# A change to a kernel

A Trainium2 kernel in raw Bass. Each change is traced through the code before it is run; then its result is given, and at the end why.

## The inputs

The reference program's inputs, by name, type and shape:

~~~text
L0_attn_x: float32 [4, 512, 256]
L0_attn_wq_codes: float32 [256, 2048]
L0_attn_wq_scales: float32 [8, 2048]
L0_attn_bq: float32 [2048]
L0_attn_wk_codes: float32 [256, 2048]
L0_attn_wk_scales: float32 [8, 2048]
L0_attn_bk: float32 [2048]
L0_attn_wv_codes: float32 [256, 2048]
L0_attn_wv_scales: float32 [8, 2048]
L0_attn_bv: float32 [2048]
L0_attn_wo_codes: float32 [2048, 256]
L0_attn_wo_scales: float32 [64, 256]
L0_attn_bo: float32 [256]
L0_ffn_W: float32 [256, 256]
L0_ffn_gate_w: float32 [8, 256]
L0_ffn_A: float32 [8, 16, 256]
L0_ffn_B: float32 [8, 256, 16]
L0_c: float32 [4, 256]
L0_wmod: float32 [256, 1536]
~~~

## The kernel

This version passes the check below. Parts that the changes do not touch are left out, as marked.

~~~python
import concourse.bass as bass
from concourse import mybir
from contextlib import ExitStack
def kernel_body(
    nc: bass.Bass,
    x: bass.AP,
    wq_codes: bass.AP,
    wq_scales: bass.AP,
    bq: bass.AP,
    wk_codes: bass.AP,
    wk_scales: bass.AP,
    bk: bass.AP,
# ... lines 13 to 25 left out
):
# ... lines 27 to 31 left out
    B, S, D = x.shape
# ... lines 33 to 35 left out
    PAIRS = FEAT // (2 * HD)
    PW = 2 * HD
    DC = D // P
    QT = S // P
# ... lines 40 to 42 left out
    SPP = SPB * B
# ... lines 44 to 53 left out
    with ExitStack() as ctx:
# ... lines 55 to 67 left out
        y_acc = sb("y_acc", [P, NT, D])
# ... lines 69 to 132 left out
        agT = sb("agT", [P, DC, ER + EXP])
        gate_rows_out = (ga_bo[0:B, 1], agT[:, :, :].rearrange("p c n -> p (c n)")[0:B, 0:D])
        bT = stage[:, 6, O:2 * O]
        w_gb = [v.rearrange("p (c o) -> p c o", c=DC) for v in (stage[:, 0], u[:, 2], u[:, 3], stage[:, 3])]
        b_gb = [stage[:, 4 + b // 2, (b % 2) * O:(b % 2 + 1) * O] for b in range(B)]
        h2T_a = pB[:, 0].rearrange("p g i k q -> p (g i k q)").rearrange("p (b c s) -> p b c s", b=2, c=DC)
        h2T_b = prob[:, :, :].rearrange("p (b c) s -> p b c s", c=DC)
        h2T_0 = z[:, 0].rearrange("p t d -> p (t d)").rearrange("p (c s) -> p c s", c=DC)
        z_2 = h2T_a[:, 0].rearrange("p c (t d) -> p (c t) d", d=D)
        h2T = [h2T_0, h2T_a[:, 1], h2T_b[:, 0], h2T_b[:, 1]]
        def chunks(v):
            return v.rearrange("p t d -> p (t d)").rearrange("p (c s) -> p c s", c=DC)
        h32 = [u[:, 0:2], u[:, 2:4], chunks(y_acc[:, (B - 1) * QT:B * QT]),
               router_space[:, :, :, :].rearrange("p h t f -> p h (t f)")]
        def halves_of(v):
            return v.rearrange("p t d -> p (t d)").rearrange("p (i s) -> p i s", s=S)
        from_x, from_z = halves_of(x_nat[:, :, :]), z[:, :, :, :].rearrange("p j t d -> p (j t d)").rearrange("p (i s) -> p i s", s=S)
# ... lines 150 to 157 stand in the diff
            return v[:, at]
        def t_lo(pb, i):
            _, v, at = T_AT[pb][i]
            return v[:, at]
        def t_hi(pb, i):
            _, v, at = T_AT[pb][i]
            return v[:, at + 1]
        def s_sum(m, i):
            return codes[m][:, (i - 1) // 2, ((i - 1) % 2) * HD:((i - 1) % 2 + 1) * HD]
        HEADS = (0, 1, 1, 0, 0, 1, 1, 0)
        GROUPS = ((0, 1, 2), (3,))
        GT = 3 * QT
        iota8 = sb("iota8", [P, GT, EXP])
        scratch = router_space[:, :, :, :].rearrange("p h t f -> p (h t f)")
        masked, cand, hot1, hot2 = (scratch[:, i * GT * EXP:(i + 1) * GT * EXP].rearrange("p (t e) -> p t e", e=EXP)
                                    for i in range(4))
# ... lines 174 to 183 left out
        y_end = [score_ps[2], o_ps[0]]
# ... lines 185 to 221 left out
        p_land = [[sem(f"p_land_{par}_{h}") for h in range(2)] for par in ("even", "odd")]
        o_mm, o_hi_ok, o_ok = sem("o_mm"), sem("o_hi_ok"), sem("o_ok")
        y_mm, y_ok = sem("y_mm"), sem("y_ok")
        yg_ok = [sem(f"yg_ok{b}") for b in range(B)]
        x1_ok, z2_tr, z2_ev = (sem(n) for n in ("x1_ok", "z2_tr", "z2_ev"))
# ... lines 227 to 232 left out
        t_subbed, t_high, t_ok = sem("t_subbed"), sem("t_high"), sem("t_ok")
# ... lines 234 to 274 left out
        def turned_quarter(par, i, t=None):
            a, k = 2 * (i // 2), 2 * (i % 2)
            return (pT32 if t is None else t)[:, par, a:a + 2, k:k + 2].rearrange("p a k i q -> p a k (i q)")
# ... lines 278 to 283 left out
        def turned(par, kt, t=None):
            return (pT32 if t is None else t)[:, par, :, kt].rearrange("p a i q -> p a (i q)")
# ... lines 286 to 326 left out
        def _(sp):
# ... lines 328 to 344 left out
            def pair(p, first=False, last=False):
                for s in range(SPP - 1 if last else SPP):
                    n = SPP * p + s
                    par = s % 2
                    sp.wait_ge(pB_ok, QT * (n + 1))
                    for a in range(G):
                        for g in range(G):
                            sp.dma_start(flat(pT32[32 * g:32 * (g + 1), par, a]),
                                         flat(pB[32 * a:32 * (a + 1), par, g])).then_inc(p_land[par][a // 2], 16)
# ... lines 354 to 356 left out
            pair(PAIRS - 1, last=True)
# ... lines 358 to 363 left out
        def _(pool):
# ... lines 365 to 375 left out
            def inverse_std(i):
                pool.wait_ge(ln_var, i + 1)
                if i > 0:
                    pool.tensor_tensor(mv[:, i % B, :, 0], mv[:, i % B, :, 0], minus_one[:, :].to_broadcast([P, QT]),
                                       ALU.mult).then_inc(neg_ok, 1)
                pool.tensor_tensor(rstd[:, i % B], var_eps[:, i % B], minus_half[:, :].to_broadcast([P, QT]),
                                   ALU.pow).then_inc(ln_rstd, 1)
                if i > 0:
                    pool.wait_ge(ln_rstd, i + 1)
                    pool.wait_ge(neg_ok, i)
                    pool.tensor_tensor(shift[:, i % B], rstd[:, i % B], mv[:, i % B, :, 0], ALU.mult).then_inc(shift_ok, 1)
            def product(m, p):
                if isinstance(p, int) and p == 0:
                    pool.wait_ge(ld_w_first[m], LDW_FIRST)
                else:
                    pool.wait_ge(ld_w[m], LDW * p)
                if m == "q":
                    pool.wait_ge(wq_scaled, p)
                pool.tensor_tensor(w32[m][:, :, :], codes[m][:, :, :], scales[m][:, :, :], ALU.mult).then_inc(w_prod[m], 1)
            def parts(m, p, j):
                if m == "v":
                    cut, done = (slice(None), slice(None), slice(None)), p
                elif m == "o":
# ... lines 399 to 405 left out
            def input_lo(b):
                for c in range(DC):
                    if b == 1 and c == 0:
                        pool.wait_ge(h_hi, 2)
                    elif b == 1:
# ... lines 411 to 415 left out
            def block_sums(m, p):
                w = w32[m]
                a11, a12, a21, a22 = w[:, 0, 0:HD], w[:, 1, 0:HD], w[:, 0, HD:PW], w[:, 1, HD:PW]
                pool.wait_ge(w_prod[m], p + 1)
                pool.tensor_tensor(s_sum(m, 1), a21, a22, ALU.add).then_inc(s_summed, 1)
                pool.tensor_tensor(s_sum(m, 3), a11, a21, ALU.subtract).then_inc(s_summed, 1)
                pool.wait_ge(s_summed, summed(m, p, 2))
                pool.tensor_tensor(s_sum(m, 2), s_sum(m, 1), a11, ALU.subtract).then_inc(s_summed, 1)
                pool.wait_ge(s_summed, summed(m, p, 3))
                pool.tensor_tensor(s_sum(m, 4), a12, s_sum(m, 2), ALU.subtract).then_inc(s_summed, 1)
# ... lines 426 to 432 left out
            def parts_s23(m, p):
                i = "qk".index(m)
                pool.wait_ge(s_summed, summed(m, p, 4))
                value = codes[m].rearrange("p c n -> p (c n)")[:, HD:3 * HD].rearrange("p (i n) -> p i n", n=HD)
                both_parts(m, parts_of(m, p) + 2, value, s_hi[:, i, 0:2], s_lo[:, i, 0:2], ones[:, 0:1].to_broadcast([P, 2, HD]))
            def parts_22(m, p):
                cut = (slice(None), 1, slice(HD, PW))
                both_parts(m, parts_of(m, p) + 3, w32[m][cut], w_hi[m][cut], w_lo[m][cut], one[:, 0:1].to_broadcast([P, HD]))
            def parts_s1(m, p):
                cut = (slice(None), 0, slice(HD, PW))
                both_parts(m, parts_of(m, p) + 4, s_sum(m, 1), w_hi[m][cut], w_lo[m][cut], one[:, 0:1].to_broadcast([P, HD]))
            def parts_s4(m, p):
                i = "qk".index(m)
                both_parts(m, parts_of(m, p) + 5, s_sum(m, 4), s_hi[:, i, 2], s_lo[:, i, 2], one[:, 0:1].to_broadcast([P, HD]))
            def mixed_low(m, src, count):
                pool.wait_ge(mix_hi, mixes(m, count))
# ... lines 449 to 460 stand in the diff
            def prob_low_by_tile(n):
                for kt in range(QT):
                    pool.wait_ge(p_hi_ok, QT * n + kt + 1)
                    pool.tensor_tensor(turned(n % 2, kt, pT_lo), turned(n % 2, kt), by_group(pT_hi, kt).bitcast(f32),
                                       ALU.subtract).then_inc(p_lo_ok, 1)
            inverse_std(0)
            parts("k", 0, 0)
            parts("q", 0, 0)
            parts("q", 0, 1)
            inverse_std(1)
            parts("v", 0, 0)
            parts("k", 0, 1)
            def gate(b):
                pool.wait_ge(y_ok, QT * (SPP * (PAIRS - 1) + SPB * (b + 1)))
                pool.wait_ge(ld_ga, 16)
                pool.tensor_tensor(y_acc[:, b * QT:(b + 1) * QT], y_acc[:, b * QT:(b + 1) * QT],
                                   ga_row[:, b:b + 1].to_broadcast([P, QT, D]), ALU.mult).then_inc(yg_ok[b], 1)
            def add_gated_bo(b):
                pool.wait_ge(ld_ga, 16)
                pool.wait_ge(bo_ok, 1)
                pool.wait_ge(ld_x[b], 16 * 2)
                if b:
                    pool.wait_ge(xb_ok[b - 1], 1)
                pool.tensor_tensor(ga_bo[:, 1], ga_row[:, b], bo_row, ALU.mult).then_inc(ga_bo_ok, 1)
                pool.wait_ge(ga_bo_ok, b + 1)
                pool.tensor_tensor(x_nat[:, b * QT:(b + 1) * QT], x_nat[:, b * QT:(b + 1) * QT],
                                   ga_bo[:, 1:2].to_broadcast([P, QT, D]), ALU.add).then_inc(xb_ok[b], 1)
            def times_gb(b):
                pool.wait_ge(ffn_ev, 2)
                pool.wait_ge(ld_gb, 16)
                pool.tensor_tensor(w_gb[b], wT[:, :, :], gb_row[:, b:b + 1].to_broadcast([P, DC, O]), ALU.mult).then_inc(wg_ok[b], 1)
                pool.tensor_tensor(b_gb[b], bT[:, :], gb_row[:, b], ALU.mult).then_inc(wg_ok[b], 1)
            def first_pair():
                for s in range(SPP):
                    if s == 0:
                        product("o", 0)
                    elif s < 3:
                        if s == 1:
                            input_lo(1)
                        inverse_std(s + 1)
# ... lines 501 to 503 left out
                    elif s == 3:
                        product("v", 1)
                    elif s == 4:
                        product("q", 1)
                        product("k", 1)
                        input_lo(3)
                    elif s == 5:
                        block_sums("q", 1)
                        block_sums("k", 1)
                        input_mix_lo(0, 1)
                    elif s == 6:
                        input_mix_lo(0, 2)
                        product("o", 1)
# ... lines 517 to 520 left out
                    else:
# ... lines 522 to 524 left out
                        input_mix_lo(0, 4)
                    if s == SPP - 1:
                        prob_low(s - 1, (s - 1) % 2)
                    elif s:
                        prob_low_by_tile(s - 1)
                input_mix_lo(0, 3)
# ... lines 531 to 536 left out
            def pair(p, last=False):
                for s in range(SPP):
                    n = SPP * p + s
                    mixed = 2 * cycle(p, s // 4) + s % 4
                    if s == 0:
                        if not (isinstance(p, int) and p == 1):
                            product("o", p)
                        parts_s1("q", p)
                        parts_s1("k", p)
                        parts_s4("q", p)
                        parts_s4("k", p)
                    elif s < 3:
                        pool.wait_ge(y_mm, DC * (n - 2))
                        parts("o", p, 2 - s)
                    elif last:
                        if s == 3:
                            add_gated_bo(0)
                            add_gated_bo(1)
                        elif s == 4:
                            gate(0)
                            pool.wait_ge(x1_ok, 1)
                            add_gated_bo(2)
                        elif s == 5:
                            inverse_std(B)
# ... lines 561 to 577 stand in the diff
                    elif s == SPP - 1:
                        v_weights_low(p)
                        parts_s23("k", p + 1)
                        parts_22("q", p + 1)
                        parts_22("k", p + 1)
# ... lines 583 to 600 stand in the diff
                pair(p)
            pair(PAIRS - 1, last=True)
            N = SPP * PAIRS
            def weighted_rows(b):
                g = (0, 0, 0, 1)[b]
                pool.wait_ge(wmat_ok, g + 1)
                rows = lora[b].rearrange("p t (e r) -> p (t e) r", e=EXP)
                weights = wmat[:, b * QT:(b + 1) * QT].rearrange("p t e -> p (t e)")
                pool.tensor_tensor(rows, rows, weights.unsqueeze(2).to_broadcast([P, QT * EXP, RANK]), ALU.mult).then_inc(hw_ok, 1)
            def attended(b):
                pool.wait_ge(yg_ok[b], 1)
                pool.wait_ge(xb_ok[b], 1)
# ... lines 613 to 626 stand in the diff
                weighted_rows(b)
        @block.scalar
        def _(act):
            load_rows(act, "k")
            load_rows(act, "q")
            act.wait_ge(c_tr, 1)
            act.activation(c_exp[:, :], qv_ps[:, 0:B * DC], ACT.Exp, scale=-1.0).then_inc(c_exped, 1)
            load_rows(act, "v")
            for i, vec in enumerate((bq, bk, bv)):
                act.dma_start(vec_raw[i * NH:(i + 1) * NH, :], vec.rearrange("(h p) -> h p", p=P)).then_inc(ld_vec, 16)
            act.wait_ge(bv_zero, 1)
            act.dma_start(bv_wo[0:1], bo.rearrange("(o d) -> o d", o=1)).then_inc(ld_bo, 16)
            def scale_codes(p):
                act.wait_ge(ld_w["q"], LDW * p)
                act.wait_ge(w_prod["q"], p)
                act.activation(codes["q"][:, :, :], codes["q"][:, :, :], ACT.Copy, scale=SCORE_SCALE).then_inc(wq_scaled, 1)
            def modulation_out(c):
# ... lines 644 to 671 left out
            def v_out(count, par, half, bank=v_ps):
                act.wait_ge(v_mm, count)
                act.activation(v_hi[:, par, 2 * half:2 * half + 2, :], v_view(bank), ACT.Copy).then_inc(v_hi_ok, 1)
# ... lines 675 to 680 left out
            def prob_high(p, s, quarters=range(4), to=pT_hi):
                for i in quarters:
# ... lines 683 to 694 left out
            def input_mix_hi(pb, i):
                act.wait_ge(t_subbed, T_SUBBED[pb, i])
                act.activation(t_hi(pb, i), t_sum(pb, i), ACT.Copy).then_inc(t_high, 1)
# ... lines 698 to 732 left out
            def exps(n, s, tiles):
                for i in tiles:
                    act.wait_ge(max_ok, QT * n + i + 1)
                    if not isinstance(n, int) or n:
# ... lines 737 to 746 left out
                if m == "o":
                    act.wait_ge(bv_ok, 2 * (p + 1))
                load_weights(act, m, p + 1)
                if s == 2:
                    scale_codes(p + 1)
            def v_weights_high(p):
                act.wait_ge(w_prod["v"], p + 2)
                act.activation(w_hi["v"][:, :, :], w32["v"][:, :, :], ACT.Copy).then_inc(w_hi_ok["v"], 1)
            def first_cycle_step(p, s):
                n = SPP * p + s
                made = cycle(p, s // 4) + 1
                o_high(n - 1)
                first_copied("q", made + 1)
                first_copied("k", made + 1)
                prob_high(p, s - 1, range(1))
                q_high(SPP + 2 * made + 1, 0, first_ps["q"])
# ... lines 763 to 768 stand in the diff
                    act.wait_ge(p_land[s % 2][h], landed(0, s))
                for kt in range(QT):
                    act.activation(by_group(pT_hi, kt), turned(s % 2, kt), ACT.Copy).then_inc(p_hi_ok, 1)
            def v_and_prob(p, s):
                n = SPP * p + s
                nxt = (s + 1) % SPP
                v_out(n + 2, batch_of(nxt) % 2, nxt % 2)
                prob_high(p, s - 1, range(1, 4))
            def first_pair():
                for s in range(SPP):
                    n = s
                    start, early = s == 0, s < 2
                    if not start and s < SPP - 1:
                        v_out(n + 1, batch_of(s) % 2, s % 2, qv_ps)
                    if s - 1 in INPUT_AT:
                        for c in range(DC):
# ... lines 785 to 813 left out
                    if s == 5:
                        input_mix_hi(0, 1)
# ... lines 816 to 837 left out
                    if s == 5:
                        input_mix_hi(0, 2)
# ... lines 840 to 843 left out
                    if s == SPP - 2:
                        input_mix_hi(0, 4)
# ... lines 846 to 848 left out
            def pair(p, last=False):
                for s in range(SPP):
                    n = SPP * p + s
                    t, now = s % 4, cycle(p, s // 4) + 1
                    end = last and s == SPP - 1
                    if end:
                        ffn_input_out(0, 0, qv_ps)
                        ffn_input_out(0, 1, ky_ps)
                    if last and s == SPP - 2:
                        ffn_normalise(0)
                    if end:
                        exps(n, s, range(QT))
                        lora_out(0)
                        o_high(n - 1)
                        for kt in range(QT):
                            act.wait_ge(end_tr, kt + 1)
                            act.activation(end_hi[:, 1, kt], end_ps[kt][:, :], ACT.Copy).then_inc(end_hi_ok, 1)
                        prob_high(p, s - 1, to=end_hi[:, 0])
                        continue
                    if t == 0:
# ... lines 869 to 874 stand in the diff
                            sum_kept(m, 7, u3, now)
                        prob_high(p, s - 1, range(1))
                        q_high(SPP + 2 * now, 1)
                        k_high(SPP + 2 * now, 1)
                        if last and s == 4:
                            act.wait_ge(ffn_tr, 2)
                            act.activation(bT[:, :], first_ps["k"][:, 0:O], ACT.Copy).then_inc(ffn_ev, 1)
                            act.wait_ge(ffn_tr, 3)
                            act.activation(agT[:, :, :], first_ps["q"][:, 0:DC * (ER + EXP)].rearrange("p (c o) -> p c o", c=DC),
                                           ACT.Copy).then_inc(ffn_ev, 1)
                        v_and_prob(p, s)
                    elif t == 3:
                        if s == SPP - 1:
                            v_weights_high(p)
                        exps(n, s, range(QT))
                        first_cycle_step(p, s)
                    else:
                        exps(n, s, range(QT))
                        for m in "qk":
                            mixed_high(m, u3 if t == 1 else u2, 2 * now - 2 + t)
                        o_high(n - 1)
                        prob_high(p, s - 1, range(1))
                        if last and s == 1:
                            act.wait_ge(ld_ga, 16)
                            act.wait_ge(bo_mm, 1)
                            act.activation(bo_row, first_ps["q"][:, 0:D], ACT.Copy).then_inc(bo_ok, 1)
                        if last and s == 2:
                            act.wait_ge(ffn_tr, 1)
                            act.wait_ge(w_ok["o"], 2 * PAIRS)
                            act.wait_ge(bv_ok, 2 * PAIRS)
                            act.activation(wT[:, :, :], first_ps["q"][:, :].rearrange("p (c o) -> p c o", c=DC), ACT.Copy).then_inc(ffn_ev, 1)
# ... lines 906 to 914 stand in the diff
                        next_weights(p, s)
                    if last and s == 0:
                        for m in "qk":
                            act.wait_ge(w_ok[m], parts_of(m, PAIRS))
                        act.wait_ge(gate_kept, 16 * 2)
                        act.dma_start(ga_row[:, :], bass.AP(gate_dram.tensor, 0, [[0, P], [2 * D, B], [1, D]])).then_inc(ld_ga, 16)
                        act.wait_ge(w_ok["v"], PAIRS)
                        act.dma_start(w_raw, ffn_w.rearrange("(c p) d -> p c d", p=P)).then_inc(ld_ffn, 16)
                    if last and s == 1:
                        for c in range(O // P):
                            act.dma_start(b_raw[:, c], lora_b[:, c * P:(c + 1) * P, :].rearrange("e p r -> p e r")).then_inc(ld_b, 16)
                        act.dma_start(a_raw, lora_a.rearrange("e r d -> (e r) d")).then_inc(ld_ffn, 16)
                        act.dma_start(g_raw, gate_w).then_inc(ld_ffn, 16)
                        act.wait_ge(product_mm["k"], products(5, now))
                    if last and 1 <= s <= B:
                        act.dma_start(x_nat[:, (s - 1) * QT:s * QT],
                                      x[s - 1].rearrange("(p t) d -> p t d", p=P)).then_inc(ld_x[s - 1], 16)
# ... lines 932 to 935 left out
            pair(PAIRS - 1, last=True)
            N = SPP * PAIRS
# ... lines 938 to 947 left out
            o_high_last(N - 1)
            ffn_normalise(1)
            o_high(N, q_hi)
# ... lines 951 to 965 left out
        def _(dve):
# ... lines 967 to 1018 left out
            def magnitude_guard(part):
# ... lines 1020 to 1024 left out
                elif part == 1:
                    dve.wait_ge(guard_step, 1)
                    dve.scalar_tensor_tensor(out=tmp[0], in0=tmp[0], scalar=0.25, in1=v, op0=ALU.max, op1=ALU.max).then_inc(guard_step, 1)
                elif part == 2:
# ... lines 1029 to 1072 left out
                dve.scalar_tensor_tensor(out=k_lo[:, :], in0=bank[:, :], scalar=bias[:, 1, head], in1=k_hi[:, :].bitcast(f32),
                                         op0=ALU.add, op1=ALU.subtract).then_inc(k_ok, 1)
            def mixed_sum(m, src, i, what, count, head):
                dve.wait_ge(product_mm[m], products(i, count))
                dve.wait_ge(kept_ok[m], kept(what, count))
                dve.scalar_tensor_tensor(out=src[m], in0=mix_ps[m][:, :], scalar=bias[:, "qk".index(m), head], in1=src[m],
                                         op0=ALU.add, op1=ALU.add).then_inc(mix_sum, 1)
            def input_mix(pb, i):
                (b11, b12), (b21, b22) = ([h32[2 * pb + j][:, c] for j in range(2)] for c in range(DC))
                if pb == 1 and i == 4:
                    dve.wait_ge(t_subbed, T_SUBBED[1, 3])
                    a, b_ = t_sum(1, 4), t_sum(1, 3)
                else:
                    if i in (2, 4):
                        dve.wait_ge(t_subbed, T_SUBBED[pb, {2: 1, 4: 2}[i]])
                    a, b_ = {1: (b12, b11), 3: (b22, b12), 2: (b22, t_sum(pb, 1)), 4: (b21, t_sum(pb, 2))}[i]
                dve.tensor_tensor(t_sum(pb, i), a, b_, ALU.subtract).then_inc(t_subbed, 1)
# ... lines 1090 to 1096 stand in the diff
                dve.tensor_tensor(v_lo[:, par, tiles], v_view(bank), v_hi[:, par, tiles].bitcast(f32),
                                  ALU.subtract).then_inc(v_lo_ok, 1)
            def o_low(count, to=(o_hi, o_lo)):
                dve.wait_ge(o_hi_ok, count)
                dve.tensor_tensor(by_tile(to[1][:, :]), in_token_order(o_ps[0][:, :]), by_tile(to[0][:, :]).bitcast(f32),
                                  ALU.subtract).then_inc(o_ok, 1)
            def o_low_last(count):
                dve.wait_ge(o_hi_ok, count)
                dve.tensor_tensor(o_lo[:, :], ky_ps[:, :], o_hi[:, :].bitcast(f32), ALU.subtract).then_inc(o_ok, 1)
            def bv_through_wo(p, heads=range(2)):
                dve.wait_ge(w_prod["o"], p + 1)
                for j in heads:
                    bv_j = bias[:, 2, bass.ds(2 * p + j, 1)]
                    if isinstance(p, int) and p == 0 and j == 0:
                        dve.wait_ge(ld_bo, 16)
                    else:
                        dve.wait_ge(bv_ok, 2 * p + j)
# ... lines 1114 to 1117 left out
            def y_add(n, b, ring, fresh, banks=y_ps, tiles=range(QT)):
                dve.wait_ge(inv_ok, n + 1)
                for t in tiles:
                    if t % 2 == 0:
                        dve.wait_ge(y_mm, DC * n + t // 2 + 1)
                    rows = y_acc[:, b * QT + t]
                    if fresh:
                        dve.tensor_scalar(rows, y_view(t, banks), inv_sum[:, ring, t:t + 1], None, ALU.mult).then_inc(y_ok, 1)
                    else:
                        dve.scalar_tensor_tensor(out=rows, in0=y_view(t, banks), scalar=inv_sum[:, ring, t:t + 1], in1=rows,
                                                 op0=ALU.mult, op1=ALU.add).then_inc(y_ok, 1)
# ... lines 1129 to 1133 left out
            def gate(b):
                dve.wait_ge(ld_ga, 16)
                dve.wait_ge(y_ok, QT * (SPP * (PAIRS - 1) + SPB * (b + 1)))
                dve.tensor_tensor(y_acc[:, b * QT:(b + 1) * QT], y_acc[:, b * QT:(b + 1) * QT],
                                  ga_row[:, b:b + 1].to_broadcast([P, QT, D]), ALU.mult).then_inc(yg_ok[b], 1)
            def attended(b):
# ... lines 1140 to 1142 left out
                dve.tensor_tensor(x_nat[:, rows], y_acc[:, rows], x_nat[:, rows], ALU.add).then_inc(x1_ok, 1)
                dve.wait_ge(x1_ok, b + 1)
            def prob_low(n, par):
                for i in range(4):
                    dve.wait_ge(p_hi_ok, 4 * n + i + 1)
                    dve.tensor_tensor(quarter(end_lo[:, 0], i), turned_quarter(par, i), quarter(end_hi[:, 0], i).bitcast(f32),
                                      ALU.subtract).then_inc(p_lo_dve, 1)
# ... lines 1150 to 1159 left out
            def turn(p, s, i):
                n = SPP * p + s
                early = isinstance(p, int) and p == 0
# ... lines 1163 to 1169 left out
            def first_pair():
                for s in range(SPP):
# ... lines 1172 to 1189 left out
                        dve.wait_ge(ld_x[2], 16)
                        row_statistics(2, 0)
                        k_low(n + 2, head_at(0, 1))
                        input_hi(1, 0)
                        row_statistics(2, 1)
                        row_statistics(2, 2)
                        row_statistics(2, 3)
                        continue
                    if s == 1:
                        variances(2)
                    turn(0, s, 0)
                    turn(0, s, 1)
                    if s == 1:
                        q_low(n + 2, head_at(0, s + 1))
                    turn(0, s, 2)
                    turn(0, s, 3)
# ... lines 1206 to 1211 stand in the diff
                        bv_through_wo(0, range(1))
                    if s in (4, 5):
                        magnitude_guard(2 * (s - 4))
                    if s == SPP - 1:
                        q_low(SPP + 1, head_at(0, SPP), first_ps["q"])
                    elif s > 1:
                        q_low(n + 2, head_at(0, s + 1))
                    if s == 2:
                        bv_through_wo(0, range(1, 2))
                    if s in (4, 5):
                        magnitude_guard(2 * (s - 4) + 1)
                    if s == SPP - 1:
                        k_low(SPP + 1, head_at(0, SPP), first_ps["k"])
                    else:
                        k_low(n + 2, head_at(0, s + 1))
                    if s == 1:
# ... lines 1228 to 1231 left out
                    elif s == SPP - 1:
                        v_low(SPP + 1, 0, 0)
                    if not early:
                        y_add(n - 2, batch_of(s - 2), (s - 2) % 4, s % 2 == 0)
                    if s == 3:
                        dve.wait_ge(zin_ok, QT)
                        dve.wait_ge(h_ev, DC * 2)
                        input_mix(0, 1)
                    elif s == 4:
                        dve.wait_ge(zin_ok, QT * (B - 1))
                        input_mix(0, 2)
                    elif s == 5:
                        input_mix(0, 4)
                        dve.wait_ge(h_tr, DC * B)
                        dve.wait_ge(h_ev, DC * B)
                        input_mix(1, 1)
            def pair(p, last=False):
                for s in range(SPP):
                    n = SPP * p + s
                    t, now = s % 4, cycle(p, s // 4) + 1
# ... lines 1252 to 1257 stand in the diff
                        for i in range(QT):
                            row_statistics(1, i)
                        o_low(n - 1)
                        for kt in range(QT):
                            end_low(kt)
                        variances(1)
                        prob_low(n - 1, (s - 1) % 2)
                        continue
                    if t == 1:
                        for m in "qk":
                            mixed_sum(m, u3, 5, "u3", now, head_at(p, s + 1))
                    elif t == 2:
                        for m in "qk":
                            mixed_sum(m, u2, 3, "u2", now, head_at(p, s + 1))
                    for i in range(QT):
                        if i == QT - 1 and isinstance(p, int) and p == 1 and s == 0:
                            input_mix_ahead()
                        turn(p, s, i)
                    inverse(n, s)
                    o_low(n - 1)
                    if s == 0:
                        bv_through_wo(p)
                    if last and s == 4:
# ... lines 1281 to 1286 stand in the diff
                        if last and s == 4:
                            variances(0)
                    elif t == 3:
                        q_low(SPP + 2 * now + 1, head_at(p, s + 1), first_ps["q"])
# ... lines 1291 to 1298 stand in the diff
                pair(p)
            pair(PAIRS - 1, last=True)
            N = SPP * PAIRS
            chained = [0]
            def chain(ins):
                chained[0] += 1
                ins.then_inc(router_step, 1)
                dve.wait_ge(router_step, chained[0])
            def wide(v):
                return v.unsqueeze(2).to_broadcast([P, v.shape[1], EXP])
            def router(g):
                batches = GROUPS[g]
                gt = QT * len(batches)
                tiles = slice(batches[0] * QT, batches[0] * QT + gt)
                cand_, hot1_, hot2_, masked_, iota_ = (t[:, 0:gt] for t in (cand, hot1, hot2, masked, iota8))
                def row(i):
                    return top[:, i, 0:gt]
# ... lines 1316 to 1327 left out
                first_greatest(masked_, row(1), hot2_)
                dve.tensor_tensor(row(3), row(1), row(0), ALU.subtract).then_inc(margin_ok, 1)
                dve.wait_ge(e2_ok, g + 1)
                chain(dve.tensor_scalar(row(5), row(4), 1.0, None, ALU.add))
                chain(dve.reciprocal(row(6), row(5)))
                chain(dve.tensor_scalar(row(5), row(6), LORA_ALPHA, None, ALU.mult))
                chain(dve.tensor_tensor(row(6), row(5), row(4), ALU.mult))
                chain(dve.tensor_tensor(hot1_, hot1_, wide(row(5)), ALU.mult))
                chain(dve.tensor_tensor(hot2_, hot2_, wide(row(6)), ALU.mult))
                dve.tensor_tensor(wmat[:, tiles], hot1_, hot2_, ALU.add).then_inc(wmat_ok, 1)
            def residual(b):
                for i in range(2 * b, 2 * b + 2):
                    dve.wait_ge(f_mm, i + 1)
                    dve.tensor_tensor(x_nat[:, 2 * i:2 * i + 2], f_banks[i][:, :].rearrange("p (t d) -> p t d", t=2),
                                      x_nat[:, 2 * i:2 * i + 2], ALU.add).then_inc(res_ok, 1)
            dve.wait_ge(iota_ok, EXP)
            o_low_last(N - 1)
# ... lines 1345 to 1353 stand in the diff
            router(0)
            router(1)
            residual(0)
            for b in range(1, B):
                residual(b)
        @block.tensor
        def _(pe):
            def three(dst, a, b_, first, last, joins=False):
                (a_hi, a_lo), (b_hi, b_lo) = a, b_
                pe.matmul(dst, a_hi, b_hi, start=first, stop=False, skip_group_check=joins)
                pe.matmul(dst, a_hi, b_lo, start=False, stop=False, skip_group_check=joins)
                return pe.matmul(dst, a_lo, b_hi, start=False, stop=last, skip_group_check=joins)
            def keep_busy(count, bank):
                for i in range(count):
                    pe.transpose(bank[:, (i % QT) * P:(i % QT + 1) * P], ident[:, :], ident[:, :])
            pe.wait_ge(ident_ok, 1)
            keep_busy(4, score_ps[0])
# ... lines 1371 to 1429 left out
            def product(dst, m, i, b, first):
                j, pb = "qk".index(m), b // 2
                a = {1: (0, slice(0, HD)), 2: (1, slice(0, HD)), 4: (1, slice(HD, PW)), 5: (0, slice(HD, PW))}
                if i in a:
                    weights = tuple(w[m][:, a[i][0], a[i][1]] for w in (w_hi, w_lo))
                else:
                    weights = tuple(w[:, j, {6: 0, 7: 1, 3: 2}[i]] for w in (s_hi, s_lo))
                if i in (1, 2, 3):
                    rows = (slice(None), 0 if i == 1 else 1, tokens(b + 1 if i == 3 else b))
                    inputs = hT_hi[rows], hT_lo[rows]
                else:
                    inputs = t_hi(pb, {4: 4, 5: 1, 6: 2, 7: 3}[i]), t_lo(pb, {4: 4, 5: 1, 6: 2, 7: 3}[i])
                return three(dst[:, :], weights, inputs, first, True, not first)
# ... lines 1443 to 1458 left out
            def weighted(n, par, vpar, j, by_tile=False):
                for kt in range(QT):
                    pe.wait_ge(p_lo_ok, 4 * n + (kt + 1 if by_tile else quarters_of(kt)))
                    cut = (slice(None), vpar, kt, slice(j * HD, (j + 1) * HD))
                    ins = three(o_ps[0][:, :], (v_hi[cut], v_lo[cut]), (pT_hi[:, kt], turned(par, kt, pT_lo)), kt == 0, kt == QT - 1)
# ... lines 1464 to 1554 left out
            def scores(p, s, q_and_k):
                n = SPP * p + s
                first = isinstance(p, int) and p == 0
                for ready, count in q_and_k:
                    pe.wait_ge(ready, count)
                for i in range(QT):
# ... lines 1561 to 1565 left out
                    else:
# ... lines 1567 to 1569 left out
                        if i == 3 and not (first and s < 3):
                            pe.wait_ge(y_ok, QT * (n - 2))
# ... lines 1572 to 1602 left out
            def weighted_ready(p, s):
                n = SPP * p + s
                pe.wait_ge(v_lo_ok, n - s % 2)
                if not (isinstance(p, int) and p == 0 and s < 3):
                    pe.wait_ge(o_ok, n - 2)
            def first_outputs(p, s):
# ... lines 1609 to 1611 left out
                weighted(n - 2, s % 2, batch_of(s - 2) % 2, j, isinstance(p, int) and p == 0)
                for i, m in enumerate("qk"):
# ... lines 1614 to 1616 left out
                    product(first_ps[m], m, 1, b, True).then_inc(product_mm[m], 1)
                next_v_tile(p, s, 0)
                for m, done in (("q", q_mm), ("k", k_mm)):
                    pe.wait_ge(kept_ok[m], kept("copy", made))
                    product(first_ps[m], m, 2, b, False).then_inc(done, 1)
                next_v_tile(p, s, 1).then_inc(v_mm, 1)
                out_projection(p, s)
            def first_pair():
                for s in range(SPP):
# ... lines 1626 to 1679 left out
                    elif s < 6:
# ... lines 1681 to 1692 left out
            def pair(p, last=False):
                for s in range(SPP):
# ... lines 1695 to 1697 left out
                    if last and s == 2:
                        pe.wait_ge(bo_ok, 1)
                    if last and s in (3, 5):
# ... lines 1701 to 1705 left out
                    if t == 0:
                        for m in "qk":
                            pe.wait_ge(kept_ok[m], kept("copy", now))
                            pe.wait_ge(w_ok[m], parts_of(m, p) + 2)
                            pe.wait_ge(t_ok, T_DONE[cy, 2])
                            product(mix_ps[m], m, 6, b, False).then_inc(product_mm[m], 1)
                        weighted_ready(p, s)
                        weighted(n - 2, s % 2, batch_of(s - 2) % 2, j)
                        for m in "qk":
                            pe.wait_ge(kept_ok[m], kept("u2", now))
                            pe.wait_ge(t_ok, T_DONE[cy, 3])
                            product(mix_ps[m], m, 7, b, False).then_inc(product_mm[m], 1)
                        next_v_tile(p, s, 0)
                        for m, done in (("q", q_mm), ("k", k_mm)):
                            pe.wait_ge(kept_ok[m], kept("u3", now))
                            pe.wait_ge(t_ok, T_DONE[cy, 4])
                            pe.wait_ge(w_ok[m], parts_of(m, p) + 3)
                            product(mix_ps[m], m, 4, b, False).then_inc(done, 1)
                        if last and s == 4:
# ... lines 1725 to 1729 left out
                    elif t < 3:
                        i = (5, 3)[t - 1]
                        for m in "qk":
                            pe.wait_ge(w_ok[m], parts_of(m, p) + 3 + t)
                            if t == 1:
                                pe.wait_ge(t_ok, T_DONE[cy, 1])
                            product(mix_ps[m], m, i, b, t == 1).then_inc(product_mm[m], 1)
                        weighted_ready(p, s)
                        weighted(n - 2, s % 2, batch_of(s - 2) % 2, j)
                        if last and s in (1, 2):
# ... lines 1740 to 1746 left out
                        if last and s == 6:
                            pe.wait_ge(mix_sum, mixes("k", 2 * now))
                            ffn_input(0)
                    elif last and s == SPP - 1:
# ... lines 1751 to 1760 left out
            pair(PAIRS - 1, last=True)
            N = SPP * PAIRS
            weighted_end(1, ky_ps)
            pe.wait_ge(o_ok, N - 2)
            weighted_end(0, o_ps[0])
            pe.wait_ge(o_ok, N - 1)
            pe.wait_ge(y_ok, QT * (N - 2))
            for t in range(QT):
                out_project(t, 0)
            pe.wait_ge(o_ok, N)
            for t in range(QT):
                out_project(t, 1, y_end, (q_hi, q_lo))
# ... lines 1773 to 1776 left out
            pe.wait_ge(y_ok, QT * (N - 1))
# ... lines 1778 to 1782 left out
            pe.wait_ge(y_ok, QT * N)
# ... lines 1784 to 1821 left out
~~~

## The check

Each version is built for the chip and then run in the instruction-level simulator with its race detector on. The run must end, and the outputs must be finite and agree with the reference within bounds. A version can fail by a data race, a semaphore race, a deadlock, NaN or inf, wrong values, a read of memory that it has not written, or a refusal by the build. The simulator fills memory that was never written with NaN and refuses most reads of bytes that still belong to an earlier tile.

## Change 1, to the kernel above

~~~diff
--- before.py
+++ after.py
@@ -150,8 +150,9 @@
         from_gb = halves_of(gb_row[:, :, :])
         T_AT = [{1: (from_x, x_parts, 0), 3: (from_x, x_parts, 2), 2: (from_x, x_parts, 4), 4: (from_x, x_parts, 6)},
                 {1: (from_z, z_parts, 0), 3: (from_z, z_parts, 2), 4: (from_gb, gb_parts, 0), 2: (h32[3], router_parts, 0)}]
-        T_SUBBED = {(0, 1): 1, (0, 2): 2, (0, 4): 3, (1, 1): 4, (0, 3): 5, (1, 3): 7, (1, 2): 8, (1, 4): 9}
-        T_DONE = {(0, 1): 1, (0, 2): 2, (0, 4): 3, (0, 3): 4, (1, 1): 5, (1, 2): 6, (1, 3): 7, (1, 4): 8}
+        T_SUBBED = {(0, 1): 1, (0, 2): 2, (0, 4): 3, (1, 1): 4, (1, 3): 5, (0, 3): 6, (1, 2): 8, (1, 4): 9}
+        T_HIGH = {(0, 1): 1, (0, 2): 2, (0, 4): 3, (0, 3): 4, (1, 1): 5, (1, 3): 6, (1, 2): 7, (1, 4): 8}
+        T_DONE = {(0, 1): 1, (0, 2): 2, (0, 4): 3, (0, 3): 4, (1, 2): 5, (1, 3): 6, (1, 4): 7, (1, 1): 8}
         T_READ_BY = {(0, 1): (0, 2), (0, 2): (0, 4), (1, 1): (1, 2), (1, 3): (1, 4)}
         def t_sum(pb, i):
             v, _, at = T_AT[pb][i]
@@ -449,12 +450,12 @@
                 hi, lo = {"q": (q_hi, q_lo), "k": (k_hi, k_lo)}[m]
                 pool.tensor_tensor(lo[:, :], src[m], hi[:, :].bitcast(f32), ALU.subtract).then_inc(mix_ok, 1)
             def input_mix_lo(pb, i):
-                pool.wait_ge(t_high, T_DONE[pb, i])
+                pool.wait_ge(t_high, T_HIGH[pb, i])
                 if (pb, i) in T_READ_BY:
                     pool.wait_ge(t_subbed, T_SUBBED[T_READ_BY[pb, i]])
                 pool.tensor_tensor(t_lo(pb, i), t_sum(pb, i), t_hi(pb, i).bitcast(f32), ALU.subtract).then_inc(t_ok, 1)
-            def prob_low(n, par):
-                for i in range(4):
+            def prob_low(n, par, quarters=range(4)):
+                for i in quarters:
                     pool.wait_ge(p_hi_ok, 4 * n + i + 1)
                     pool.tensor_tensor(turned_quarter(par, i, pT_lo), turned_quarter(par, i), quarter(pT_hi, i).bitcast(f32),
                                        ALU.subtract).then_inc(p_lo_ok, 1)
@@ -561,17 +562,19 @@
                         elif s == 6:
                             gate(1)
                     elif s == 3:
-                        if isinstance(p, int) and p == 1:
-                            input_mix_lo(1, 2)
                         product("v", p + 1)
                         product("q", p + 1)
                         if not (isinstance(p, int) and p == 1):
                             product("k", p + 1)
                     elif s == 4:
                         if isinstance(p, int) and p == 1:
+                            input_mix_lo(1, 3)
+                        block_sums("q", p + 1)
+                        if isinstance(p, int) and p == 1:
                             input_mix_lo(1, 4)
-                        block_sums("q", p + 1)
                         block_sums("k", p + 1)
+                        if isinstance(p, int) and p == 1:
+                            input_mix_lo(1, 1)
                     elif s == 6:
                         pool.wait_ge(product_mm["k"], products(7, cycle(p, 1) + 1))
                         parts_s23("q", p + 1)
@@ -583,18 +586,18 @@
                     if s % 4 in (1, 2):
                         for m in "qk":
                             mixed_low(m, u3 if s % 4 == 1 else u2, mixed)
-                    if last and s == 5:
-                        times_gb(0)
-                    if not (last and s == SPP - 1):
+                    if isinstance(p, int) and p == 1 and s == 3:
+                        prob_low(n - 1, 0, range(1))
+                        product("k", p + 1)
+                        prob_low(n - 1, 0, range(1, 2))
+                        input_mix_lo(1, 2)
+                        prob_low(n - 1, 0, range(2, 4))
+                    elif not (last and s == SPP - 1):
                         prob_low(n - 1, (s - 1) % 2)
                     if s == 4 and not last:
                         pool.wait_ge(k_mm, SPP + 2 * cycle(p, 1) + 1)
                         parts_1("q", p + 1)
                         parts_1("k", p + 1)
-                    if isinstance(p, int) and p == 1 and s in (2, 3):
-                        input_mix_lo(1, (1, 3)[s - 2])
-                    if isinstance(p, int) and p == 1 and s == 3:
-                        product("k", p + 1)
             first_pair()
             pair(1)
             with pool.Fori(2, PAIRS - 1) as p:
@@ -613,14 +616,14 @@
                 rows = slice(b * QT, (b + 1) * QT)
                 pool.tensor_tensor(x_nat[:, rows], y_acc[:, rows], x_nat[:, rows], ALU.add).then_inc(x1_ok, 1)
             attended(1)
+            times_gb(0)
+            add_gated_bo(3)
+            inverse_std(B + 1)
             times_gb(1)
-            inverse_std(B + 1)
-            add_gated_bo(3)
             gate(2)
             attended(2)
+            times_gb(2)
             inverse_std(B + 2)
-            pool.wait_ge(x1_ok, B)
-            times_gb(2)
             inverse_std(B + 3)
             times_gb(3)
             for b in range(B):
@@ -763,6 +766,8 @@
                 k_high(SPP + 2 * made + 1, 0, first_ps["k"])
                 if isinstance(p, int) and p == 0:
                     input_mix_hi(0, 3)
+                if isinstance(p, int) and p == 1 and s == 3:
+                    input_mix_hi(1, 2)
                 v_and_prob(p, s)
             def prob_high_by_tile(s):
                 for h in range(2):
@@ -869,6 +874,8 @@
                         exps(n, s, range(3))
                         for m in "qk":
                             sum_kept(m, 6, u2, now)
+                        if isinstance(p, int) and p == 1 and s == 4:
+                            input_mix_hi(1, 4)
                         exps(n, s, range(3, QT))
                         o_high(n - 1)
                         for m in "qk":
@@ -906,9 +913,8 @@
                         v_and_prob(p, s)
                     if last and s == 4:
                         act.dma_start(gb_row[:, :], bass.AP(gate_dram.tensor, D, [[0, P], [2 * D, B], [1, D]])).then_inc(ld_gb, 16)
-                    if isinstance(p, int) and p == 1 and s < 4:
-                        for i in ((), (1,), (2,), (3, 4))[s]:
-                            input_mix_hi(1, i)
+                    if isinstance(p, int) and p == 1 and s in (1, 2):
+                        input_mix_hi(1, (1, 3)[s - 1])
                     if s == SPP - 2 and not last:
                         next_bias(p)
                     if not last and s < 4:
@@ -1090,7 +1096,7 @@
             def input_mix_ahead():
                 dve.wait_ge(h_lo, DC * B)
                 dve.tensor_tensor(t_sum(1, 4), h32[2][:, 1], h32[2][:, 0], ALU.subtract).then_inc(t_subbed, 1)
-                dve.wait_ge(t_subbed, 6)
+                dve.wait_ge(t_subbed, 7)
             def v_low(count, par, half, bank=v_ps):
                 dve.wait_ge(v_hi_ok, count)
                 tiles = slice(2 * half, 2 * half + 2)
@@ -1206,6 +1212,8 @@
                     inverse(n, s)
                     if not early:
                         o_low(n - 1)
+                    if s == SPP - 2:
+                        input_mix(1, 3)
                     if s == SPP - 1:
                         input_mix(0, 3)
                     if s == 2:
@@ -1252,6 +1260,8 @@
                     nxt = (s + 1) % SPP
                     for i in range(QT):
                         maximum(n, i)
+                    if isinstance(p, int) and p == 1 and s == 4:
+                        input_mix(1, 4)
                     if last and s == SPP - 1:
                         inverse(n, s)
                         dve.wait_ge(x1_ok, 2)
@@ -1281,6 +1291,8 @@
                         attended(0)
                         for i in range(QT):
                             row_statistics(0, i)
+                    if isinstance(p, int) and p == 1 and s == 3:
+                        input_mix(1, 2)
                     if t == 0:
                         q_low(SPP + 2 * now, head_at(p, s + 1))
                         k_low(SPP + 2 * now, head_at(p, s + 1))
@@ -1291,8 +1303,6 @@
                         k_low(SPP + 2 * now + 1, head_at(p, s + 1), first_ps["k"])
                     v_low(n + 2, batch_of(nxt) % 2, nxt % 2)
                     y_add(n - 2, batch_of(s - 2), (s - 2) % 4, isinstance(p, int) and p == 1 and s == 0)
-                    if isinstance(p, int) and p == 1 and s in (1, 2, 3):
-                        input_mix(1, (3, 2, 4)[s - 1])
             first_pair()
             pair(1)
             with dve.Fori(2, PAIRS - 1) as p:
@@ -1345,9 +1355,9 @@
             y_add(N - 3, B - 2, 1, False)
             o_low(N, to=(q_hi, q_lo))
             y_add(N - 2, B - 1, 3, False)
+            y_add(N - 1, B - 1, 2, False, y_end)
             dve.wait_ge(x1_ok, 3)
             statistics(2)
-            y_add(N - 1, B - 1, 2, False, y_end)
             gate(B - 1)
             attended(B - 1)
             statistics(B - 1)
~~~

### Trace

1. Hunks in order.
- Tables: `T_SUBBED`, new `T_HIGH`, and `T_DONE` reordered.
- Pool: `input_mix_lo` waits on `T_HIGH`; `prob_low` takes `quarters`.
- Pool, pair 1: low parts move to s=3 (1,2) and s=4 (1,3), (1,4), (1,1). `product("k")` moves between quarters of `prob_low`. `times_gb(0)` leaves last s=5.
- Pool tail: `times_gb`, `add_gated_bo(3)` and `inverse_std` reordered; `wait_ge(x1_ok, B)` removed.
- Scalar: high parts (1,1) and (1,3) at s=1, 2; (1,2) in `first_cycle_step`; (1,4) at s=4.
- Vector: `input_mix_ahead` waits for 7. `input_mix(1,3)` runs in first pair s=6, (1,2) in pair 1 s=3, (1,4) in pair 1 s=4. `y_add(N-1)` comes before `statistics(2)`.

2. Do the `t_subbed` counts match? With SPP=8, Vector issues s=3 (0,1)=1; s=4 (0,2)=2; s=5 (0,4)=3 and (1,1)=4; s=6 (1,3)=5; s=7 (0,3)=6. Pair 1: s=0 `input_mix_ahead`=7, s=3 (1,2)=8, s=4 (1,4)=9. The table has 5, 6, 8, 9 for (1,3), (0,3), (1,2), (1,4). Only Vector increments it. All agree.

3. `t_high` on Scalar: first pair (0,1), (0,2), (0,4), (0,3) = 1..4. The last comes from `first_cycle_step` at p=0. Pair 1: s=1 (1,1)=5, s=2 (1,3)=6, s=3 (1,2)=7, s=4 (1,4)=8. `first_cycle_step` at s=7 is excluded by `s == 3`. `T_HIGH` matches.

4. `t_ok` on Pool: first pair (0,1), (0,2), (0,4), then (0,3) after the loop: 1..4. Pair 1: s=3 (1,2)=5; s=4 (1,3)=6, (1,4)=7, (1,1)=8. `T_DONE` matches. PE consumes 2, 3, 4 at t=0 through products 6, 7, 4, and 1 at t=1 through product 5, so for the (1, i) inputs the order of need equals the order of production.

5. Values. `h32` unpacks to b11=h32[2][:,0], b12=h32[3][:,0], b21=h32[2][:,1], b22=h32[3][:,1]. (1,3) is b22-b12. `t_sum(1,2)` lies at h32[3][:,0], so it destroys b12. Is every reader of b12 earlier? (1,1) and (1,3) are counts 4 and 5, and Vector waits for 7 before count 8. (1,2) = b22 - t_sum(1,1), whose count 4 is waited for. (1,4) = t_sum(1,4) - t_sum(1,3), that is (b21-b11)-(b22-b12), with 7 and 5 waited for. The Trainium skill (VectorE page) says a same-engine read-after-write needs a semaphore; each one here has it.

6. Is `from_z[:, 2]` free at first pair s=6? At s=5 Vector has already executed `dve.wait_ge(h_tr, DC * B)` and `dve.wait_ge(h_ev, DC * B)`, so all transposes out of z are done and h32[3] is written. Any other tenant of `from_z[:, 2]` would stand in omitted lines; the printed ones show none.

7. Overwrites by parts. `router_parts` is defined out of sight. If it is the other view of `router_space`, `t_hi(1,2)` lands on b22. `input_mix_hi(1,2)` waits for 8, after both readers of b22. Pool's `input_lo(3)` also reads h32[3]; `dve.wait_ge(h_lo, DC * B)` precedes count 7, so both (1,2) writes follow it. `t_lo` in place over `t_sum`: (1,1) waits for 8 and (1,3) for 9 through `T_READ_BY`. (1,2) and (1,4) have no later reader except their own high part, covered by `T_HIGH`.

8. Deadlock, pair 1 s=3 (n=11). Pool runs quarter 0 (`p_hi_ok` 41), product k, quarter 1 (42), low (1,2) (`t_high` 7), quarters 2-3. Scalar runs `prob_high(range(1))`, the q and k highs, high (1,2), then `v_and_prob` with quarters 1..3. High (1,2) needs count 8, which Vector issues after `o_low(n - 1)`; Scalar's `o_high(n-1)` lies earlier. There is no loop. Product k waits for its load by `next_weights`, whose step is not visible. Even at the end of Scalar's s=3 it needs only Scalar's own quarters, not Pool's low part of n=10. In the pairs of the `Fori`, `product("k", p+1)` also precedes all of `prob_low`.

9. Pair 1 s=4 (n=12). Pool starts with low (1,3), needing count 9, which Vector issues after four `maximum`. Those need PE's scores of 12, fed by q and k made at s=3 by Scalar and Vector. Tile 3 needs `y_ok` 40, reached by `y_add(9)` in step 11. None needs Pool's s=4. PE's product 6 needs `t_ok` 5, given at Pool s=3. Scalar's `sum_kept(m, 6, ...)` waits for product 6, then does high (1,4). Product 7 needs 6, and product 4 needs 7, which needs `t_high` 8. `block_sums("q")` between them waits only for Pool's own `w_prod` and `s_summed`. PE's `weighted(10)` needs only quarters finished at Pool s=3. The chain ends.

10. Split `prob_low`: par is literal 0, and (3-1)%2 = 0. Quarters 0, 1, 2-3 run in order, four `p_lo_ok` increments. The `elif` prevents a second run, and k's product runs once.

11. `times_gb(0)` later: its writes stage[:,0] and stage[:,4,0:O] still signal `wg_ok[0]`, and its own waits travel with it. No printed write takes those bytes in between.

12. Removed `pool.wait_ge(x1_ok, B)`: what did it protect? `times_gb(2)` writes u[:,3] and stage[:,5,0:O]. If u holds the u2/u3 sums (definition hidden), their last reads are `mixed_low` on Pool at last s=5 and 6, and `mixed_low` itself waits `mix_hi` for Scalar's read. `times_gb(1)` writes u[:,2] without that wait. For stage[:,5], the raw a, b, g transposes are consumed at last s=4, and `gate(2)`, still ahead of `times_gb(2)`, waits `y_ok` through batch 2, much later on PE. No printed reader depends on x1 of batch 3, though the stage layout is omitted.

13. `add_gated_bo(3)` earlier: it waits `xb_ok[2]`, `ld_x[3]` and `ga_bo_ok` 4, all satisfied before or during last s=4. `inverse_std(B+1)` needs `variances(1)` in Vector's last step, which needs `x1_ok` 2 from `attended(1)`, already issued. `x1_ok` goes 1 (Vector), 2, 3 (Pool), 4 (Vector after waiting for 3), so the increments stay ordered.

14. `y_add(N-1)` before `statistics(2)`: it waits `y_mm` for y_end. PE issues that after `pe.wait_ge(o_ok, N)`, met by `o_low(N)` ahead of it. Between those lines no PE wait needs statistics of batch 2. `y_ok` order N-2, N-1 is unchanged, and `gate(2)` needs only counts through N-3. This closes too.

15. Weighing. Counts, overwrites and waits agree on all three engines. The riskiest new access is `input_mix(1,3)` writing `from_z[:, 2]` in the first pair, closed by `dve.wait_ge(h_tr, DC * B)`. Next is `times_gb(2)` without its wait, closed as far as printed by `gate(2)`'s `y_ok` wait. The remaining risk is in hidden aliases of u, z and stage. The forecast is a pass.

Verdict before the run: it passes the check (chance of passing: 85 in 100).

### Result

The version failed with a data race.

~~~text
RaceCondition: Single-core race (core 0)
READ(y_acc) without proper synchronization with prior op WRITE(y_acc) which is DVE instruction #1190, but this READ is only synchronized with DVE instructions through #1189.
Prior Instruction I-4345 : DVE TensorScalarPtr wait:S[y_mm]>=125 out=[dt.float32@y_acc_set+3072:[[4096, 128], [1, 256]]] in=[dt.float32@y_set:[[512, 128], [1, 256]], dt.float32@inv_sum_set+12:[[16, 128], [1, 1]], dt.float32@y_acc_set+3072:[[4096, 128], [1, 256]]] op0=AluOpType.mult reverse0=False op1=AluOpType.add reverse1=False apply_transpose=False is_tensor_scalar_addr=False is_scalar_tensor_tensor=True is_tensor_tensor_scan=False negate_second_output=False  update:S[y_ok]++1
Current Instruction I-4352 : DVE TensorScalarPtr wait:S[y_mm]>=127 out=[dt.float32@y_acc_set+3072:[[4096, 128], [1, 256]]] in=[dt.float32@score2_set:[[512, 128], [1, 256]], dt.float32@inv_sum_set+8:[[16, 128], [1, 1]], dt.float32@y_acc_set+3072:[[4096, 128], [1, 256]]] op0=AluOpType.mult reverse0=False op1=AluOpType.add reverse1=False apply_transpose=False is_tensor_scalar_addr=False is_scalar_tensor_tensor=True is_tensor_tensor_scan=False negate_second_output=False  update:S[y_ok]++1
~~~

## Trying a fix

The message concerns two Vector instructions. I-4345, #1190, waits for `y_mm` 125, which is `DC * 62 + 1`: tile 0 of `y_add(N - 2, ...)`, with N = 64. I-4352 waits for `y_mm` 127: tile 0 of `y_add(N - 1, ...)`. Both use `y_acc` at 3072, tile 12, batch 3, and the second reads as `in1` what the first wrote. The change made them adjacent by moving `y_add(N - 1, ...)` before `dve.wait_ge(x1_ok, 3)` and `statistics(2)`, whose left-out waits likely covered the write. `y_mm` 127 carries only what PE awaited through `o_ok` N, so likely `o_low(N)` as #1189. A repair can await the four increments of `y_add(N - 2)`: `y_ok` 63 * 4 = 252. Waiting on it keeps the new order. `y_add(N - 3)` serves batch 2, so that neighbour is safe.

~~~diff
--- before.py
+++ after.py
@@ -1356,4 +1356,5 @@
             o_low(N, to=(q_hi, q_lo))
             y_add(N - 2, B - 1, 3, False)
+            dve.wait_ge(y_ok, QT * (N - 1))
             y_add(N - 1, B - 1, 2, False, y_end)
             dve.wait_ge(x1_ok, 3)
~~~

Only `y_add` raises `y_ok`, four times per call, so 252 is reached exactly when all tiles of `y_add(N - 2)` are written, and all four reads of batch 3 follow. The awaited increments come from earlier instructions of the same queue, so no new cycle arises. The remaining risk is a second fault hidden behind this one, in the reordered Pool tail, where `wait_ge(x1_ok, B)` went and the layout of `stage` and `u` is left out. Chance of passing: 85 in 100.

The patched version passed the check.

The run confirms that waiting for 252 on `y_ok` clears the reported race and that no second fault stops the check; nothing ran on a chip. It does not show what `statistics` supplied before, which the try guessed from left-out lines. The patch cures the fault with a real completion order. It orders slightly more than the reported pair needs, since tile 0 needs only its own earlier write, and keeps the change whole.

## Why change 1 failed

For the race detector, a same-engine Vector read needs a wait or an explicit drain that covers the earlier write; by the Trainium skill's VectorE page, the automatic DRAIN after each operation does not make a same-engine read-after-write safe. Before the change, `x1_ok` 3 reached only `y_ok` 248 through `gate(2)`, so the cover likely came from a wait inside `statistics`, not printed. On a chip (not run), that page reports one intervening Vector operation removed the measured stale read; here three intervene, so likely only the checker objects.

The trace in hindsight. Step 14 failed. It examined the moved `y_add(N - 1, B - 1, 2, False, y_end)` for deadlock and for `y_ok` order, then wrote "This closes too" without asking which bytes it reads. Step 5 had cited the rule that a same-engine read-after-write needs a semaphore, yet step 14 did not apply it to `in1=rows`.

The printed code was enough to raise the doubt, though the body of `out_project` is not shown: both calls name B - 1, `y_add` waits only on `inv_ok` and `y_mm`, and PE's printed `y_ok` wait before the `y_end` projections is `QT * (N - 2)`, while `pe.wait_ge(y_ok, QT * (N - 1))` comes after them. Step 14 itself noted that `gate(2)` reaches only N-3, which shows that the neighbouring `x1_ok` wait does not cover the write either.

Step 15's "waits agree on all three engines" is therefore false, and the fault did not lie in the hidden aliases of u, z and stage to which it assigned the remaining risk. The patched version passes with those accesses unchanged. Step 13 also erred on one count, without harm: `ga_bo_ok` 4 is not reached by last s=4, since the first product inside `add_gated_bo(3)` gives it in Pool's tail. The counts recomputed in steps 2 to 4 stand.

To carry over. When a change moves or removes what stands between a write and a later read of the same bytes on one engine, as between two accumulations into one tile, check that some wait before the read covers the completion of the write. Follow each semaphore that the reader waits on back through the other engine and compute the exact count that it proves.
